# A change to a kernel

A Trainium2 kernel in raw Bass. Each change is traced through the code before it is run; then its result is given, and at the end why.

## The kernel

This version passes the check below. Parts that the changes do not touch are left out, as marked.

~~~python
from contextlib import ExitStack
import concourse.bass as bass
from concourse import mybir
ALU = mybir.AluOpType
ACT = mybir.ActivationFunctionType
F32 = mybir.dt.float32
I32 = mybir.dt.int32
BF16 = mybir.dt.bfloat16
AX_X = mybir.AxisListType.X
P = 128
D = 64
DEG = 32
QUADS = P // DEG
OCT = 8
PAIRS = OCT // 2
OCTS_PER_IT = P // (QUADS * OCT)
RING = 8
ROW = 2 * D
MASKED = -3.0e38
FLT_MAX = 3.4028234663852886e38
EPS = 1e-5
SAMPLES = 625
HALF = 7
CHUNK = 7
L_SCORES = 2
L_SOFTMAX = 3
L_NORM = 4
L_ATTEND = 5
L_H2 = 6
L_FF = 6
L_PMA = 7
L_BACK = 8
L_MASK2 = 11
L_SEED = 12
L_SEED_T = 13
L_WEIGHTS = 14
L_POOL = 15
L_DEC1 = 16
L_DEC2 = 17
L_OUT = 18
L_Y = 19
class Step:
    def __init__(self, group, at, octets):
        self.group, self.at, self.looped, self.octets = group, at, not isinstance(group, int), octets
    def octet(self, lag):
        return self.group * 8 + (self.at - lag)
    def batch(self, lag):
        return self.group * 4 + (self.at - lag) // 2
    def iteration(self, lag):
        return self.group * 2 + (self.at - lag) // 4
    def round(self, lag):
        return self.group + (self.at - lag) // RING
    def slot(self, lag, n):
        return (self.at - lag) % n
    def has(self, lag):
        return self.looped or 0 <= self.at - lag < self.octets
    def has_batch(self, lag):
        return (self.at - lag) % 2 == 0 and (self.looped or 0 <= self.at - lag < self.octets)
    def has_iteration(self, lag):
        return (self.at - lag) % 4 == 0 and (self.looped or 0 <= self.at - lag < self.octets)
def wait(eng, sem, count):
    if isinstance(count, int) and count <= 0:
        return
    eng.wait_ge(sem, count)
def wait_apart(eng, sem, count, passed):
    if isinstance(count, int) and count <= 0:
        return
    eng.wait_ge(sem, count)
    if not isinstance(count, int):
        eng.sem_inc(passed, 1)
def gnn_kernel(nc, a, out):
    x, src, dst = a["x"], a["src"], a["dst"]
    w = {k[len("L0_gnn_"):]: v for k, v in a.items() if k.startswith("L0_gnn_")}
    N, E = x.shape[0], src.shape[0]
    ITS = -(-N // P)
    NPAD = ITS * P
    LAST = N - (ITS - 1) * P
    OCTETS = ITS * OCTS_PER_IT
    WINDOW = E // SAMPLES
    CHUNKS = ITS // CHUNK
    assert x.shape[1] == D and SAMPLES * WINDOW == E and ITS % (2 * HALF) == 0 and ITS % (2 * CHUNK) == 0
    SEARCHES = ITS // HALF
    LOOP_FROM = L_Y + 1
    GROUPS = (OCTETS - LOOP_FROM) // RING - 2
    LOOP_TO = LOOP_FROM + RING * GROUPS
    END = OCTETS + L_Y
    EARLY = (LOOP_TO - 1 - L_Y) // OCTS_PER_IT + 1
    NORM_PARTS = 7
    PARTS = [(EARLY * i // NORM_PARTS, EARLY * (i + 1) // NORM_PARTS) for i in range(NORM_PARTS)] + [(EARLY, ITS)]
    assert LOOP_TO + 1 + 2 * NORM_PARTS < END
    with ExitStack() as ctx:
        def sb(name, shape, dt=F32):
            return ctx.enter_context(nc.sbuf_tensor(name, shape, dt))
        def sem(name):
            return ctx.enter_context(nc.semaphore(name))
        table = nc.dram_tensor("node_table", (NPAD, ROW), F32).ap()
        dst_rows = dst.rearrange("(r n) -> r n", n=WINDOW)
        dst_samples = nc.dram_tensor("dst_samples", (1, SAMPLES), I32).ap()
        src_padded = nc.dram_tensor("src_padded", (E + D, 1), I32).ap()
        gathered_all = sb("gathered", [P, max(RING * OCT * ROW, 2 * HALF * WINDOW)])
        gathered = gathered_all[:, 0:RING * OCT * ROW].rearrange("p (s n) -> p s n", s=RING)
        probs_diag = sb("probs_diag", [P, 2, 2 * OCT, P])
        qT = sb("qT", [P, 4, 512])
        avT = sb("avT", [P, 2, 512])
        hT = sb("hT", [P, RING, 512])
        h2 = sb("h2", [P, 2, 512])
        xb = sb("xb", [P, 2, 512])
        xp = sb("xp", [P, 2, 512])
        xp_rows = sb("xp_rows", [P, RING, 512])
        empty = sb("empty", [P, 512])
        consts = sb("consts", [P, 512])
# ... lines 112 to 137 left out
        ident = sb("ident", [P, P])
# ... lines 139 to 146 left out
        node_f = sb("node_f", [P, ITS])
        eps = sb("eps", [P, 1])
        wtab = sb("wtab", [D + 1, ROW])
        wlin = sb("wlin", [D, D])
        ff_diag = sb("ff_diag", [P, P])
        pma_diag = sb("pma_diag", [P, P])
        vo_diag = sb("vo_diag", [P, P])
        seed_u = sb("seed_u", [P, 38])
        mats = {n: sb(n, [D, D]) for n in ("enc_out", "p_out", "p_ff", "d_out", "d_ff", "wvo2", "wvo3")}
        borrowed = probs_diag[:, :, :, :].rearrange("p b t n -> p (b t n)")
        wraw = borrowed[0:D + 1, 0:3 * D]
        p_in = borrowed[0:D, 3 * D:6 * D]
        d_in = borrowed[0:D, 6 * D:9 * D]
        wqT = borrowed[0:D, 9 * D:10 * D + 1]
        wkT = borrowed[0:D, 11 * D:12 * D]
        wvT2, wo2, wkT2, wide, wv23 = (
            borrowed[0:D, i * D:(i + 2) * D].rearrange("p (a b) -> p a b", a=2) for i in range(12, 22, 2))
        cols = sb("cols", [P, 24])
        COLS = ["b_lin", "ff_b", "pma_b", "seed", "bq2", "bk2", "bv2", "bo2", "bff2", "bv3", "bo3", "bff3",
                "qs", "b1", "b3", "c2", "bv1", "bo1"]
        col = {n: i for i, n in enumerate(COLS)}
        def c_(n, rows_=D):
            return cols[0:rows_, col[n]:col[n] + 1]
# ... lines 170 to 179 left out
        hflat = hT[:, :, :].rearrange("p s n -> p (s n)")
        trow = hflat[:, 0:2 * CHUNK * ROW].rearrange("p (b n) -> p b n", b=2)
        xflat = xp_rows[:, :, :].rearrange("p s n -> p (s n)")
        src_win = xflat[:, 0:2 * HALF * DEG].bitcast(I32).rearrange("p (h n) -> p h n", h=2)
        src_slots = xflat[:, 2 * HALF * DEG:4 * HALF * DEG].bitcast(I32).rearrange(
            "p (h n) -> p h n", h=2)
        spare = 2 * CHUNK * ROW
        flags2 = [hflat[:, spare + i * WINDOW:spare + (i + 1) * WINDOW] for i in range(2)]
        flags1 = [hflat[:, spare + 2 * WINDOW:spare + 2 * WINDOW + SAMPLES],
                  probs[:, :, :].rearrange("p s n -> p (s n)")[:, 0:SAMPLES]]
        xin = qT[:, :, :].rearrange("p s n -> p (s n)")[:, 0:2 * CHUNK * D].rearrange(
            "p (b t n) -> p b t n", b=2, t=CHUNK)
        xinT = avT[:, :, :].rearrange("p s n -> p (s n)")[0:D, 0:CHUNK * P]
        nodeT = h2[:, :, :].rearrange("p s n -> p (s n)")[0:D + 1, 0:CHUNK * P]
        samples = xb[:, :, :].rearrange("p s n -> p (s n)")[:, 0:SAMPLES].bitcast(I32)
        ps = ctx.enter_context(nc.psum_tensor("ps", [P, 8, 512], F32))
        B_Q, B_HX, B_S, B_AV, B_FF, B_POOL, B_SEED = 0, 1, 2, 4, 5, 6, 7
        ps_scores = ps[:, B_S:B_S + 2, :].rearrange("p h n -> p (h n)").rearrange("p (h n) -> p h n", h=2)[:, :, 0:256]
        ps_slots = ps_scores.rearrange("p h (t j) -> p h t j", j=DEG)
        ps_iota = ps[:, B_S, 256:256 + DEG]
        ps_seed = ps[:, B_SEED, 0:P]
        ps_seedT = ps[:, B_POOL, P:2 * P]
        ps_fin = ps[:, B_POOL, 2 * P:3 * P]
        psf = ps[:, :, :].rearrange("p b n -> p (b n)")
        ps_xT = psf[0:D, 0:CHUNK * P]
        ps_node = psf[0:D, 1024:1024 + CHUNK * P]
        ps_row = psf[:, 2048:2048 + CHUNK * ROW]
        w_in = sem("w_in")
        samples_out = sem("samples_out")
        samples_in = sem("samples_in")
        pad_out = sem("pad_out")
        x_in = [sem("x_in0"), sem("x_in1")]
        tab_out = [sem("tab_out0"), sem("tab_out1")]
# ... lines 213 to 226 left out
        t_rowc = sem("t_rowc")
# ... lines 228 to 244 left out
        q_ps = sem("q_ps")
        q_sb = sem("q_sb")
        h_ps = sem("h_ps")
        h_sb = sem("h_sb")
        s_ps = sem("s_ps")
        av_ps = sem("av_ps")
        av_sb = sem("av_sb")
        vo_ps = sem("vo_ps")
        h2_sb = sem("h2_sb")
        ff_ps = sem("ff_ps")
        xb_sb = sem("xb_sb")
        pma_ps = sem("pma_ps")
        xp_sb = sem("xp_sb")
        back_ps = sem("back_ps")
# ... lines 259 to 268 left out
        p_diag = sem("p_diag")
# ... lines 270 to 299 left out
        def steps(eng, body):
            for t in range(LOOP_FROM):
                body(Step(0, t, OCTETS))
            with eng.Fori(0, GROUPS) as group:
                for k in range(RING):
                    body(Step(group, LOOP_FROM + k, OCTETS))
            for t in range(LOOP_TO, END + 1):
                body(Step(0, t, OCTETS))
        WEIGHT_LOADS = []
        def vec(name, lo=0, hi=D):
            return w[name][lo:hi].rearrange("(n o) -> n o", o=1)
        def load(dst_ap, src_ap):
            WEIGHT_LOADS.append((dst_ap, src_ap))
# ... lines 313 to 339 left out
        DIAG_LOADS = [(ff_diag[0:D, 0:D], w["enc_ff_w"]), (ff_diag[D:P, D:P], w["enc_ff_w"]),
                      (pma_diag[0:D, 0:D], w["pma_lin_w"]), (pma_diag[D:P, D:P], w["pma_lin_w"])]
        ALL_WEIGHTS = 16 * (len(WEIGHT_LOADS) + len(DIAG_LOADS))
        ROWS_PER_PART = 14
        ROW_PARTS = ITS // ROWS_PER_PART
        @block.sync
        def _(sp):
# ... lines 347 to 355 left out
            sp.wait_ge(samples_out, 16)
            sp.dma_start(samples, dst_samples.broadcast_to((P, SAMPLES))).then_inc(samples_in, 16)
            for d_, s_ in WEIGHT_LOADS[early:]:
                sp.dma_start(d_, s_).then_inc(w_in, 16)
# ... lines 360 to 362 left out
            def load_chunk(c, b):
                sp.dma_start(xin[:, b], x[bass.ds(c * (CHUNK * P), CHUNK * P), :].rearrange(
                    "(t p) d -> p t d", p=P)).then_inc(x_in[b], 16)
            def store_chunk(c, b):
                sp.dma_start(table[bass.ds(c * (CHUNK * P), CHUNK * P), :].rearrange("(t p) n -> p t n", p=P),
                             trow[:, b].rearrange("p (t n) -> p t n", t=CHUNK)).then_inc(tab_out[b], 16)
            load_chunk(0, 0)
            load_chunk(1, 1)
            with sp.Fori(0, CHUNKS // 2 - 2) as g:
                for b in range(2):
                    sp.wait_ge(t_rowc, g * 2 + (b + 1))
                    store_chunk(g * 2 + b, b)
                    load_chunk(g * 2 + (b + 2), b)
            sp.wait_ge(t_rowc, CHUNKS - 3)
            store_chunk(CHUNKS - 4, 0)
            load_chunk(CHUNKS - 2, 0)
            sp.wait_ge(t_rowc, CHUNKS - 2)
            store_chunk(CHUNKS - 3, 1)
            base = (CHUNKS - 1) * CHUNK * P
            sp.dma_start(xin[0:LAST, 1, CHUNK - 1], x[N - LAST:N, :]).then_inc(x_tail, 16)
            sp.wait_ge(x_tail, 16)
            sp.dma_start(xin[:, 1, 0:CHUNK - 1], x[base:N - LAST, :].rearrange("(t p) d -> p t d", p=P)
                         ).then_inc(x_in[1], 16)
            for b in range(2):
                sp.wait_ge(t_rowc, CHUNKS - 1 + b)
                store_chunk(CHUNKS - 2 + b, b)
            sp.wait_ge(dve_zero, 2)
# ... lines 390 to 417 left out
        ROWS_LOADED = 16 * (QUADS * ROW_PARTS + sum(1 for q in range(QUADS) if LAST > q * DEG))
        @block.gpsimd
        def _(pool):
# ... lines 421 to 424 left out
            pool.wait_ge(pool_zero, 4)
            def one_where_zero(view, pattern, base, mult=1):
                nc.gpsimd.affine_select(out=view, in_=view, compare_op=ALU.not_equal, fill=1.0, base=base,
                                        pattern=pattern, channel_multiplier=mult).then_inc(pool_cst, 1)
            one_where_zero(ident[:, :], [[-1, P]], 0)
            one_where_zero(shift[:, 0, :], [[-1, P]], -1)
# ... lines 431 to 436 left out
            def gather_windows(table_ap, size, index, target, h, landed):
                for t in range(HALF):
                    pool.indirect_dma_start(
                        out=target[:, h, t * size:(t + 1) * size], out_offset=None, in_=table_ap,
                        in_offset=bass.IndirectOffsetOnAxis(ap=index[:, h, t:t + 1], axis=0),
                    ).then_inc(landed[h], 16)
# ... lines 443 to 452 left out
            for h in range(2):
                pool.wait_ge(sidx_ready, SEARCHES - 1 + h)
                gather_windows(src_padded, DEG, sidx, src_win, h, swin_in)
            pool.wait_ge(idx_ready, RING)
            pool.wait_ge(tab_out[0], 16 * (CHUNKS // 2))
            pool.wait_ge(tab_out[1], 16 * (CHUNKS // 2))
            def step(s):
                if not s.has(0):
                    return
                wait_apart(pool, av_ps, s.octet(RING - 1), pool_passed)
                wait_apart(pool, idx_ready, s.octet(-1), pool_passed)
                for t in range(OCT):
                    pool.indirect_dma_start(
                        out=gathered[:, s.slot(0, RING), t * ROW:(t + 1) * ROW], out_offset=None, in_=table,
                        in_offset=bass.IndirectOffsetOnAxis(ap=idx[:, s.slot(0, RING), t:t + 1], axis=0),
                    ).then_inc(g_in[s.slot(0, RING)], 16)
            steps(pool, step)
        @block.tensor
        def _(pe):
            pe.wait_ge(w_in, ALL_WEIGHTS)
            pe.wait_ge(prep, 1)
            pe.transpose(ps[0:D, 0, 0:D + 1], wraw[:, 0:D], ident[0:D + 1, 0:D + 1]).then_inc(prep_pe, 1)
            pe.transpose(ps[0:D, 1, 0:D], wraw[0:D, D:2 * D], ident[0:D, 0:D]).then_inc(prep_pe, 1)
            pe.transpose(ps[0:D, 2, 0:D], wraw[0:D, 2 * D:3 * D], ident[0:D, 0:D]).then_inc(prep_pe, 1)
            pe.transpose(ps[0:D, 3, 0:D], p_in[:, D:2 * D], ident[0:D, 0:D]).then_inc(prep_pe, 1)
            pe.matmul(ps[0:D, 4, 0:1], p_in[:, 0:D], c_("seed"), start=True, stop=True).then_inc(prep_pe, 1)
            pe.transpose(ps[0:D, 5, 0:D], p_in[:, 2 * D:3 * D], ident[0:D, 0:D]).then_inc(prep_pe, 1)
            pe.transpose(ps[0:D, 6, 0:D], d_in[:, 2 * D:3 * D], ident[0:D, 0:D]).then_inc(prep_pe, 1)
            pe.wait_ge(prep, 2)
            def both(t):
                return t.rearrange("p a b -> p (a b)")
            pe.matmul(ps[0:D + 1, 0, 0:D], wqT, wkT, start=True, stop=True).then_inc(prep_pe, 1)
            pe.matmul(ps[:, 1, 0:D], both(wvT2), mats["enc_out"][:, :], start=True, stop=True).then_inc(prep_pe, 1)
            pe.matmul(ps[:, 2, 0:1], both(wo2), c_("bv1"), start=True, stop=True).then_inc(prep_pe, 1)
            pe.matmul(ps[:, 3, 0:1], both(wkT2), c_("qs"), start=True, stop=True).then_inc(prep_pe, 1)
            pe.matmul(ps[:, 4, 0:1], both(wide), c_("bk2"), start=True, stop=True).then_inc(prep_pe, 1)
            pe.matmul(ps[0:D, 5, 0:1], mats["p_out"][:, :], c_("bv2"), start=True, stop=True).then_inc(prep_pe, 1)
            pe.matmul(ps[0:D, 6, 0:1], mats["d_out"][:, :], c_("bv3"), start=True, stop=True).then_inc(prep_pe, 1)
            pe.matmul(ps[0:D, 7, 0:D], wv23[:, 0, :], mats["p_out"][:, :], start=True, stop=True).then_inc(prep_pe, 1)
            pe.matmul(ps[0:D, 7, D:2 * D], wv23[:, 1, :], mats["d_out"][:, :], start=True, stop=True
                      ).then_inc(prep_pe, 1)
            pe.wait_ge(prep, 3)
            with pe.Fori(0, CHUNKS // 2) as g:
                for b in range(2):
                    n = g * 2 + (b + 1)
                    wait_apart(pe, x_in[b], g * 16 + 16, pe_passed)
                    for t in range(CHUNK):
                        mm = pe.transpose(ps_xT[:, t * P:(t + 1) * P], xin[:, b, t, :], ident[:, :])
                    mm.then_inc(t_xT, 1)
                    wait_apart(pe, t_xTc, n, pe_passed)
                    pe.matmul(ps_node[:, 0:512], wlin[:, :], xinT[:, 0:512], start=True, stop=True)
                    pe.matmul(ps_node[:, 512:CHUNK * P], wlin[:, :], xinT[:, 512:CHUNK * P], start=True, stop=True
                              ).then_inc(t_node, 1)
                    wait_apart(pe, t_nodec, n, pe_passed)
                    for t in range(CHUNK):
                        mm = pe.matmul(ps_row[:, t * ROW:(t + 1) * ROW], nodeT[:, t * P:(t + 1) * P], wtab[:, :],
                                       start=True, stop=True)
                    mm.then_inc(t_row, 1)
            pe.wait_ge(start_kept, SEARCHES)
            pe.wait_ge(t_rowc, CHUNKS)
            pe.matmul(ps[:, 0, 0:ITS], shift[:, 0, :], starts[:, 0:ITS], start=True, stop=False)
            pe.matmul(ps[:, 0, 0:ITS], shift[:, 1, :], starts[:, 1:ITS + 1], start=False, stop=True
                      ).then_inc(shifted, 1)
            pe.wait_ge(counted, 1)
            for q in range(QUADS):
                pe.matmul(ps[:, 1, q * P:q * P + ITS], seed_perm[:, q, :], counts[:, :], start=True, stop=True)
            pe.matmul(ps[:, 2, 0:ITS], pool_perm, counts[:, :], start=True, stop=True).then_inc(permuted, 1)
            pe.wait_ge(counts_read, 1)
            def turn(s, c, bank):
                for p in range(PAIRS):
                    lo = 2 * p * ROW + c
                    mm = pe.transpose(ps[:, bank, p * P:(p + 1) * P],
                                      gathered[:, s.slot(0, RING), lo:lo + 2 * ROW - 1:2], ident[:, :])
                return mm
            def step(s):
                if s.has(0):
                    wait(pe, q_sb, s.octet(0))
                    pe.wait_ge(g_in[s.slot(0, RING)], s.round(0) * (16 * OCT) + 16 * OCT)
                    turn(s, 0, B_Q).then_inc(q_ps, 1)
                    if s.has(L_BACK + 1):
# ... lines 533 to 545 left out
                    fin_op(s, L_OUT, hid2_ok, ps_fin[0:D, :], mats["d_ff"], hid2)
                if s.has_iteration(L_WEIGHTS):
                    wait(pe, p2_norm, s.iteration(L_WEIGHTS) + 1)
                    pe.transpose(ps_seedT, scores2[:, :], ident[:, :]).then_inc(seedT_ps, 1)
                if s.has(L_ATTEND):
                    if s.slot(L_ATTEND, 2) == 0:
                        wait(pe, p_diag, s.batch(L_ATTEND) * 4 + 4)
                    wait(pe, h2_sb, s.octet(L_ATTEND))
                    for p in range(PAIRS):
                        for h in range(2):
                            lo = (2 * p + h) * ROW + 1
                            mm = pe.matmul(ps[D * h:D * h + D, B_AV, p * P:(p + 1) * P],
                                           gathered[:, s.slot(L_ATTEND, RING), lo:lo + ROW - 1:2],
                                           probs_diag[:, s.slot(L_ATTEND, 4) // 2,
                                                      OCT * h + PAIRS * s.slot(L_ATTEND, 2) + p, :],
                                           start=True, stop=True)
                    mm.then_inc(av_ps, 1)
                if s.has_batch(L_SCORES):
                    wait(pe, p_norm, s.batch(L_SCORES))
                    wait(pe, q_sb, s.octet(L_SCORES - 2))
                    wait_apart(pe, h_sb, s.octet(L_SCORES - 2), pe_passed)
                    for par in range(2):
                        for p in range(PAIRS):
                            for q in range(QUADS):
                                for h in range(2):
                                    lo = p * P + DEG * q
                                    hi = D * h
                                    mm = pe.matmul(
# ... lines 574 to 577 left out
                                        start=True, stop=True)
                    mm.then_inc(s_ps, 1)
                if s.has_iteration(L_POOL):
                    wait(pe, weights2_ok, s.iteration(L_POOL) + 1)
                    wait(pe, y_ok, s.iteration(L_POOL))
                    wait(pe, back_sb, s.octet(L_POOL - OCTS_PER_IT))
                    for c in range(OCTS_PER_IT):
                        mm = pe.matmul(ps[DEG * c:DEG * c + DEG, B_POOL, :],
                                       weights2[:, c].rearrange("p t a -> p (t a)"),
                                       xp_rows[:, (s.slot(L_POOL, RING) + c) % RING, :], start=True, stop=True)
                    mm.then_inc(pool_ps, 1)
                if s.has(L_FF):
                    wait(pe, xp_sb, s.octet(L_FF))
                    wait(pe, h2_sb, s.octet(L_FF - 1))
                    pe.matmul(ps[:, B_FF, :], ff_diag[:, :], h2[:, s.slot(L_FF, 2), :], start=True, stop=True
                              ).then_inc(ff_ps, 1)
                if s.has(L_ATTEND):
                    wait(pe, av_sb, s.octet(L_ATTEND - 1))
                    pe.matmul(ps[:, B_AV, :], vo_diag[:, :], avT[:, s.slot(L_ATTEND, 2), :], start=True, stop=True
                              ).then_inc(vo_ps, 1)
                if s.has_iteration(L_DEC1):
                    fin_op(s, L_DEC1, pooledT_ok, ps_fin[0:D, :], mats["wvo2"], pooledT)
                if s.has_iteration(L_DEC2):
                    fin_op(s, L_DEC2, pvec_ok, ps_fin[0:D, :], mats["wvo3"], pvec)
                if s.has_iteration(L_OUT):
                    if s.has_iteration(L_WEIGHTS):
                        wait(pe, weights2_ok, s.iteration(L_WEIGHTS) + 1)
                    fin_op(s, L_OUT, decr_ok, ps_fin[:, 0:D], decr, ident)
                if s.has(L_BACK):
# ... lines 607 to 611 left out
                    for p in range(PAIRS):
                        mm = pe.transpose(ps[:, B_HX, p * P:(p + 1) * P],
                                          xp[:, s.slot(L_BACK, 2), p * P:(p + 1) * P], ident[:, :])
                    mm.then_inc(back_ps, 1)
                    c = s.slot(L_BACK, OCTS_PER_IT)
                    if c == 0:
                        wait(pe, s2_sb, s.iteration(L_BACK))
                    for p in range(PAIRS):
                        mm = pe.matmul(ps_seed[DEG * c:DEG * c + DEG, :], seed_u[:, 6 - 2 * p:38 - 2 * p],
                                       xp[:, s.slot(L_BACK, 2), p * P:(p + 1) * P],
                                       start=(p == 0), stop=(p == PAIRS - 1))
                    mm.then_inc(seed_ps, 1)
            def fin_op(s, lag, ready, out_, lhs, rhs):
                wait_apart(pe, ready, s.iteration(lag) + 1, pe_passed)
                if rhs is ident:
                    mm = pe.transpose(out_, lhs[:, :], rhs[0:lhs.shape[0], 0:lhs.shape[0]])
                else:
                    mm = pe.matmul(out_, lhs[:, :], rhs[:, :], start=True, stop=True)
                mm.then_inc(fin_ps, 1)
            steps(pe, step)
        @block.scalar
        def _(act):
            def copy(o, i):
                return nc.scalar.activation(o, i, ACT.Copy)
            act.wait_ge(w_in, ALL_WEIGHTS)
            act.wait_ge(dve_zero, 1)
            def table_chunk(g, b):
                n = g * 2 + (b + 1)
                act.wait_ge(t_xT, n)
                copy(xinT, ps_xT).then_inc(t_xTc, 1)
                act.wait_ge(t_node, n)
                nc.scalar.activation(nodeT[0:D, :], ps_node, ACT.Identity, bias=c_("b_lin")).then_inc(t_nodec, 1)
                act.wait_ge(t_row, n)
                wait(act, tab_out[b], g * 16)
                copy(trow[:, b, :], ps_row).then_inc(t_rowc, 1)
            table_chunk(0, 0)
            table_chunk(0, 1)
            with act.Fori(1, CHUNKS // 2) as g:
                table_chunk(g, 0)
                table_chunk(g, 1)
            def step(s):
                if s.has(0):
                    act.wait_ge(q_ps, s.octet(-1))
                    wait(act, s_ps, s.batch(4) + 1)
                    copy(qT[:, s.slot(0, 4), :], ps[:, B_Q, :]).then_inc(q_sb, 1)
                    act.wait_ge(h_ps, s.octet(-1))
                    wait(act, h2_sb, s.octet(RING - 1))
                    copy(hT[:, s.slot(0, RING), :], ps[:, B_HX, :]).then_inc(h_sb, 1)
                if s.has_iteration(L_DEC2):
                    wait(act, fin_ps, s.iteration(L_DEC2) * 6 + 2)
                    nc.scalar.activation(hid1[:, :], ps_fin[0:D, :], ACT.Identity, bias=c_("b1")).then_inc(hid1_ok, 1)
                if s.has_iteration(L_OUT):
                    wait(act, fin_ps, s.iteration(L_OUT) * 6 + 4)
                    nc.scalar.activation(hid2[:, :], ps_fin[0:D, :], ACT.Identity, bias=c_("b3")).then_inc(hid2_ok, 1)
                if s.has_iteration(L_SEED_T):
                    wait(act, s2_diff, s.iteration(L_SEED_T) + 1)
                    nc.scalar.activation(scores2[:, :], scores2[:, :], ACT.Exp).then_inc(p2_exp, 1)
                if s.has(L_PMA):
                    act.wait_ge(pma_ps, s.octet(L_PMA - 1))
                    wait(act, seed_ps, s.octet(L_PMA + 1))
                    nc.scalar.activation(xp[:, s.slot(L_PMA, 2), :], ps[:, B_FF, :], ACT.Relu,
                                         bias=c_("pma_b", P)).then_inc(xp_sb, 1)
                if s.has(L_ATTEND):
                    act.wait_ge(av_ps, s.octet(L_ATTEND - 1))
                    wait(act, vo_ps, s.octet(L_ATTEND + 1))
                    copy(avT[:, s.slot(L_ATTEND, 2), :], ps[:, B_AV, :]).then_inc(av_sb, 1)
                if s.has_batch(L_SOFTMAX):
                    wait(act, s_diff, s.batch(L_SOFTMAX) + 1)
                    nc.scalar.activation(ps_scores, ps_scores, ACT.Exp).then_inc(p_exp, 1)
                if s.has_iteration(L_DEC1):
                    wait(act, fin_ps, s.iteration(L_DEC1) * 6 + 1)
                    copy(pooledT[:, :], ps_fin[0:D, :]).then_inc(pooledT_ok, 1)
                if s.has(L_BACK):
                    act.wait_ge(back_ps, s.octet(L_BACK - 1))
                    wait(act, pool_ps, s.iteration(L_BACK) - 1)
                    copy(xp_rows[:, s.slot(L_BACK, RING), :], ps[:, B_HX, :]).then_inc(back_sb, 1)
                if not s.looped and s.at == LOOP_TO + 2:
                    deviation(0, EARLY, 1)
            def deviation(lo, hi, n):
                act.wait_ge(ln_ok, 5 * n)
                nc.scalar.activation(lnv[:, 3, lo:hi], lnv[:, 2, lo:hi], ACT.Sqrt, bias=eps[:, 0:1], scale=1.0
                                     ).then_inc(ln_std, 1)
# ... lines 694 to 696 left out
        def _(dve):
            V = nc.vector
            chained = [0]
            def link(ins):
                chained[0] += 1
                ins.then_inc(dve_chain, 1)
                dve.wait_ge(dve_chain, chained[0])
            V.memset(ff_diag[:, :], 0.0)
            V.memset(pma_diag[:, :], 0.0)
            V.memset(vo_diag[:, :], 0.0)
            V.memset(wtab[:, :], 0.0)
            link(V.memset(nodeT[D:D + 1, :], 1.0))
            V.memset(xin[:, :, :, :], 0.0).then_inc(dve_zero, 1)
            V.memset(seed_u[:, :], 0.0)
            V.memset(starts[:, ITS:ITS + 1], float(E))
            V.memset(eps[:, :], EPS)
# ... lines 713 to 716 left out
            def rows_of_group(g, h):
                for t in range(HALF):
                    wait(dve, sampled, g * HALF + (t - 1))
                    V.tensor_scalar(flags1[(h * HALF + t) % 2], samples, node_f[:, bass.ds(g * HALF + t, 1)], None, ALU.is_lt, ALU.add,
                                    accum_out=count1[:, h, t:t + 1]).then_inc(sampled, 1)
                dve.wait_ge(sampled, g * HALF + HALF)
                V.tensor_scalar(row_f[:, h, :], count1[:, h, :], -1.0, 0.0, ALU.add, ALU.max).then_inc(row_ok, 1)
                dve.wait_ge(row_ok, g + 1)
                V.tensor_copy(win_idx[:, h, :], row_f[:, h, :]).then_inc(win_idx_ready, 1)
            def starts_of_group(g, h, rounds):
                dve.wait_ge(win_in[h], rounds * (16 * HALF) + 16 * HALF)
                for t in range(HALF):
                    wait(dve, searched, g * HALF + (t - 1))
                    V.tensor_scalar(flags2[(h * HALF + t) % 2], windows[:, h, t * WINDOW:(t + 1) * WINDOW],
                                    node_f[:, bass.ds(g * HALF + t, 1)], None, ALU.is_lt, ALU.add,
                                    accum_out=below[:, h, t:t + 1]).then_inc(searched, 1)
                dve.wait_ge(searched, g * HALF + HALF)
                V.scalar_tensor_tensor(start_f[:, h, :], row_f[:, h, :], float(WINDOW), below[:, h, :],
                                       ALU.mult, ALU.add).then_inc(start_ok, 1)
                dve.wait_ge(start_ok, g + 1)
                V.tensor_copy(sidx[:, h, :], start_f[:, h, :]).then_inc(sidx_ready, 1)
                V.tensor_copy(starts[:, bass.ds(g * HALF, HALF)], start_f[:, h, :]).then_inc(start_kept, 1)
            def indices_of_group(g, h, rounds):
                dve.wait_ge(swin_in[h], rounds * (16 * HALF) + 16 * HALF)
                V.transpose(src_slots[:, h, :], src_win[:, h, :]).then_inc(src_turned, 1)
                wait_apart(dve, src_turned, g + 1, dve_passed)
                V.tensor_copy(idx_all[:, bass.ds(g * (HALF * DEG), HALF * DEG)], src_slots[:, h, :]
                              ).then_inc(src_kept, 1)
# ... lines 745 to 747 left out
            marked = [0]
            def mark(ins):
                marked[0] += 1
                ins.then_inc(prep, 1)
                dve.wait_ge(prep, marked[0])
            starts_of_group(0, 0, 0)
            rows_of_group(2, 0)
            dve.wait_ge(w_in, ALL_WEIGHTS)
            dve.wait_ge(pool_cst, 2 + 3 + 2 * QUADS)
            V.tensor_reduce(quad_of[:, :], ident[:, :].rearrange("p (a j) -> p a j", j=DEG), AX_X, ALU.add)
            V.tensor_reduce(tile_of[:, :], ident[:, :].rearrange("p (c t a) -> p t c a", c=QUADS, t=OCT),
                            mybir.AxisListType.XY, ALU.add)
            mark(V.tensor_copy(wtab[0:D, 1:ROW:2], ident[0:D, 0:D]))
            for t in (wo2[:, 0, :], wo2[:, 1, :]):
                V.tensor_copy(t, mats["enc_out"][:, :])
            starts_of_group(1, 1, 0)
            indices_of_group(0, 0, 0)
            dve.wait_ge(prep_pe, 7)
            V.tensor_copy(wqT, ps[0:D, 0, 0:D + 1])
            V.tensor_copy(wkT, ps[0:D, 1, 0:D])
            for i in range(2):
                V.tensor_copy(wvT2[:, i, :], ps[0:D, 2, 0:D])
                V.tensor_copy(wkT2[:, i, :], ps[0:D, 3, 0:D])
                V.tensor_copy(wv23[:, i, :], ps[0:D, 5 + i, 0:D])
            link(V.tensor_scalar(c_("qs"), ps[0:D, 4, 0:1], c_("bq2"), D ** -0.5, ALU.add, ALU.mult))
            mark(V.tensor_copy(wide.rearrange("p a b -> p (a b)"), c_("qs").broadcast_to((D, P))))
            rows_of_group(3, 1)
            dve.wait_ge(prep_pe, 16)
            V.tensor_scalar(wtab[:, 0:ROW:2], ps[0:D + 1, 0, 0:D], D ** -0.5, None, ALU.mult)
            V.tensor_copy(vo_diag[0:D, 0:D], ps[0:D, 1, 0:D])
            V.tensor_copy(vo_diag[D:P, D:P], ps[D:P, 1, 0:D])
            V.tensor_tensor(c_("bo1", P), ps[:, 2, 0:1], c_("bo1", P), ALU.add)
            V.tensor_copy(seed_u[0:D, 6:7], ps[0:D, 3, 0:1])
            V.tensor_copy(seed_u[D:P, 7:8], ps[D:P, 3, 0:1])
            V.tensor_copy(c_("c2", P), ps[:, 4, 0:1])
            V.tensor_tensor(c_("b3"), ps[0:D, 6, 0:1], c_("bo3"), ALU.add)
            link(V.tensor_tensor(c_("b1"), ps[0:D, 5, 0:1], c_("bo2"), ALU.add))
# ... lines 785 to 800 left out
            V.tensor_copy(idx[:, :, :].rearrange("p s t -> p (s t)"), idx_all[:, 0:RING * OCT]
                          ).then_inc(idx_ready, RING)
            dve.wait_ge(shifted, 1)
            V.tensor_tensor(counts[:, :], ps[:, 0, 0:ITS], starts[:, 0:ITS], ALU.subtract).then_inc(counted, 1)
# ... lines 805 to 811 left out
            V.tensor_copy(ps_iota, iota_j[:, :])
            V.tensor_scalar(nonempty[:, :], ps[:, 2, 0:ITS], 0.0, None, ALU.is_gt).then_inc(counts_read, 1)
            dve.wait_ge(counts_read, 1)
            indices_of_group(SEARCHES - 1, 1, SEARCHES // 2 - 1)
            dve.wait_ge(src_kept, SEARCHES)
            def by_slot(ap):
                return ap.rearrange("p (t j) -> p t j", j=DEG)
            iota_slots = iota_j[:, :].unsqueeze(1).broadcast_to((P, 2, DEG))
            def step(s):
                if s.has(L_H2):
                    wait(dve, vo_ps, s.octet(L_H2 - 1))
                    wait(dve, ff_ps, s.octet(L_H2 + 1))
                    V.scalar_tensor_tensor(h2[:, s.slot(L_H2, 2), :], ps[:, B_AV, :], c_("bo1", P),
                                           hT[:, s.slot(L_H2, RING), :], ALU.add, ALU.add).then_inc(h2_sb, 1)
                if s.has_batch(L_SOFTMAX):
                    n = s.batch(L_SOFTMAX)
                    dve.wait_ge(s_ps, n + 1)
                    V.tensor_tensor(
                        empty[:, :].rearrange("p (h t j) -> p h t j", h=2, j=DEG),
                        ps_iota.unsqueeze(1).unsqueeze(1).broadcast_to((P, 2, OCT, DEG)),
                        count_slot[:, bass.ds(n * 16, 16)].rearrange("p (t h) -> p h t", h=2).unsqueeze(3).broadcast_to(
                            (P, 2, OCT, DEG)), ALU.is_ge).then_inc(mask_ok, 1)
                    dve.wait_ge(mask_ok, n + 1)
                    V.scalar_tensor_tensor(ps_scores, empty[:, :].rearrange("p (h n) -> p h n", h=2), MASKED, ps_scores,
                                           ALU.mult, ALU.add).then_inc(s_sb, 1)
                if s.has_iteration(L_Y):
                    y_rows(s)
# ... lines 839 to 856 left out
                if s.has_batch(L_SOFTMAX):
                    dve.wait_ge(s_top, n + 1)
                    V.tensor_tensor(ps_slots, ps_slots,
                                    top[:, :].rearrange("p (h t) -> p h t", h=2).unsqueeze(3).broadcast_to(
                                        (P, 2, OCT, DEG)), ALU.subtract).then_inc(s_diff, 1)
                if s.has_batch(L_NORM):
                    dve.wait_ge(p_sum, n + 1)
                    V.reciprocal(share[:, :], total[:, :]).then_inc(p_share, 1)
                if s.has_batch(L_NORM):
                    dve.wait_ge(p_share, n + 1)
                    V.tensor_tensor(pr.rearrange("p (h t j) -> p h t j", h=2, j=DEG), ps_slots,
                                    share[:, :].rearrange("p (h t) -> p h t", h=2).unsqueeze(3).broadcast_to(
                                        (P, 2, OCT, DEG)), ALU.mult).then_inc(p_norm, 1)
                    dve.wait_ge(p_norm, n + 1)
                    wait(dve, av_ps, s.octet(L_NORM + 2))
                    to_diagonal(s, pr, 0, QUADS // 2)
                if s.has_iteration(L_DEC2):
                    m = s.iteration(L_DEC2)
                    wait(dve, fin_ps, m * 6 + 3)
                    V.scalar_tensor_tensor(pvec[:, :], ps_fin[0:D, :], c_("bff2"), hid1[:, :], ALU.add, ALU.max
                                           ).then_inc(pvec_ok, 1)
                if s.has_iteration(L_OUT):
                    out_rows(s)
                if s.has_iteration(L_WEIGHTS):
                    wait(dve, seedT_ps, s.iteration(L_WEIGHTS) + 1)
                    wait(dve, pool_ps, s.iteration(L_WEIGHTS))
                    V.tensor_tensor(
# ... lines 884 to 886 left out
                        quad_of[:, :].unsqueeze(1).unsqueeze(1).broadcast_to((P, OCTS_PER_IT, OCT, QUADS)),
                        ALU.mult).then_inc(weights2_ok, 1)
                part = -1 if s.looped else s.at - (LOOP_TO + 1)
                if part == 0:
# ... lines 891 to 895 left out
                    wait(dve, ff_ps, s.octet(L_FF - 1))
                    wait(dve, pma_ps, s.octet(L_FF + 1))
                    V.scalar_tensor_tensor(xb[:, s.slot(L_FF, 2), :], ps[:, B_FF, :], c_("ff_b", P),
                                           h2[:, s.slot(L_FF, 2), :], ALU.add, ALU.max).then_inc(xb_sb, 1)
                if part >= 0:
                    norm_scale(part)
                if s.has_batch(L_NORM):
                    to_diagonal(s, pr, QUADS // 2, QUADS)
                if s.has_iteration(L_MASK2):
                    m = s.iteration(L_MASK2)
                    wait(dve, s2_sb, m)
                    V.tensor_tensor(empty2[:, :].rearrange("p (a j) -> p a j", j=DEG),
                                    iota_j[:, :].unsqueeze(1).broadcast_to((P, QUADS, DEG)),
                                    count_seed[:, bass.ds(m, 1), :].rearrange("p m a -> p (m a)").unsqueeze(2)
                                    .broadcast_to((P, QUADS, DEG)), ALU.is_ge).then_inc(m2_cmp, 1)
                    dve.wait_ge(m2_cmp, m + 1)
                    V.tensor_scalar(empty2[:, :], empty2[:, :], MASKED, None, ALU.mult).then_inc(m2_ok, 1)
                if s.has_iteration(L_SEED):
                    m = s.iteration(L_SEED)
# ... lines 915 to 930 left out
                if s.has_iteration(L_POOL):
# ... lines 932 to 939 left out
                    V.tensor_reduce(pooled[:, :], pool_part[:, :].rearrange("p (t d) -> p d t", d=D), AX_X, ALU.add
                                    ).then_inc(pooled_ok, 1)
                if s.has(0):
                    if s.looped or 1 <= s.at <= OCTETS - RING:
                        dve.wait_ge(g_in[s.slot(1, RING)], s.round(1) * (16 * OCT) + 16 * OCT)
                        V.tensor_copy(idx[:, s.slot(1, RING), :], idx_all[:, bass.ds(s.octet(1 - RING) * OCT, OCT)]
                                      ).then_inc(idx_ready, 1)
            def to_diagonal(s, pr, first, last):
                for q in range(first, last):
                    lo = DEG * q
                    V.transpose(probs_diag[lo:lo + DEG, s.slot(L_NORM, 4) // 2, :, lo:lo + DEG],
                                pr[lo:lo + DEG, :].rearrange("p (t j) -> p t j", j=DEG)).then_inc(p_diag, 1)
            def out_rows(s):
                m = s.iteration(L_OUT)
                if s.has_iteration(L_WEIGHTS):
                    dve.wait_ge(seedT_ps, s.iteration(L_WEIGHTS) + 1)
                dve.wait_ge(fin_ps, m * 6 + 5)
                V.scalar_tensor_tensor(dec[:, :], ps_fin[0:D, :], c_("bff3"), hid2[:, :], ALU.add, ALU.max
                                       ).then_inc(dec_ok, 1)
                dve.wait_ge(dec_ok, m + 1)
                V.tensor_scalar(decr[:, :], dec[:, :], 0.0, FLT_MAX, ALU.max, ALU.min).then_inc(decr_ok, 1)
            def y_rows(s):
                if s.at == L_Y:
                    dve.wait_ge(rows_in, ROWS_LOADED)
                m = s.iteration(L_Y)
                dve.wait_ge(fin_ps, m * 6 + 6)
                row = rows[:, bass.ds(m, 1), :].rearrange("p m d -> p (m d)")
                V.scalar_tensor_tensor(row, ps_fin[:, 0:D], nonempty[:, bass.ds(m, 1)], row, ALU.mult, ALU.add
                                       ).then_inc(y_ok, 1)
                dve.wait_ge(y_ok, m + 1)
                V.bn_stats(stats[:, bass.ds(m, 1), :].rearrange("p m n -> p (m n)"), row).then_inc(stats_ok, 1)
            def moments(lo, hi, before):
                dve.wait_ge(stats_ok, hi)
# ... lines 973 to 977 left out
                dve.wait_ge(ln_ok, done + 3)
                V.scalar_tensor_tensor(half, half, D / 4.0, half, ALU.mult, ALU.mult).then_inc(ln_ok, 1)
                V.tensor_scalar(mean, mean, 0.5, None, ALU.mult)
                dve.wait_ge(ln_ok, done + 4)
                link(V.tensor_tensor(var, var, half, ALU.add))
                V.tensor_scalar(var, var, 1.0 / D, None, ALU.mult).then_inc(ln_ok, 1)
            def by_row(part, i):
                lo, hi = PARTS[part]
                return lnv[:, i, lo:hi].unsqueeze(2).broadcast_to((P, hi - lo, D))
            def norm_shift(part):
                lo, hi = PARTS[part]
                if lo in (0, EARLY):
                    first, last = (0, EARLY) if lo == 0 else (EARLY, ITS)
                    dve.wait_ge(ln_std, 1 if lo == 0 else 2)
                    V.reciprocal(lnv[:, 4, first:last], lnv[:, 3, first:last]).then_inc(ln_inv, 1)
                V.tensor_tensor(rows[:, lo:hi, :], rows[:, lo:hi, :], by_row(part, 0), ALU.subtract
                                ).then_inc(ln_shifted, 1)
            def norm_scale(part):
                lo, hi = PARTS[part]
                dve.wait_ge(ln_inv, 1 if lo < EARLY else 2)
                dve.wait_ge(ln_shifted, part + 1)
                V.tensor_tensor(rows[:, lo:hi, :], rows[:, lo:hi, :], by_row(part, 4), ALU.mult).then_inc(normed, 1)
            steps(dve, step)
            moments(EARLY, ITS, 1)
            norm_shift(NORM_PARTS)
            norm_scale(NORM_PARTS)
_OUT = (12500, 64)
def kernel(**inputs):
# ... lines 1006 to 1010 left out
    for name, value in inputs.items():
        arr = np.ascontiguousarray(value)
        arrays[f"in_{name}"] = arr
        args[name] = nc.dram_tensor(f"in_{name}", arr.shape, mybir.dt.from_np(arr.dtype), kind="ExternalInput").ap()
    out = nc.dram_tensor("out_rows", _OUT, F32, kind="ExternalOutput").ap()
# ... lines 1016 to 1019 left out
~~~

## The check

Each version is built for the chip and then run in the instruction-level simulator with its race detector on. The run must end, and the outputs must be finite and agree with the reference within bounds. A version can fail by a data race, a semaphore race, a deadlock, NaN or inf, wrong values, a read of memory that it has not written, or a refusal by the build. The simulator fills memory that was never written with NaN and refuses most reads of bytes that still belong to an earlier tile. The race detector takes semaphore waits and drains, with what follows from them, as order. Queue order serves between TensorE's matmuls and transposes, except in the row-tile case below; on another engine it does not order a compute instruction's write after an earlier compute instruction's read, whatever the distance. It also counts as data races, when nothing orders them, two engines on one PSUM bank and 32-partition quadrant, reads included; two matmuls from different row tiles of one tiling mode into one bank and quadrant; and two Pool instructions in which different Q7 cores both read or both write the same 16 partitions, the cores being counted from each operand's start partition. A wait on an engine's compute instruction covers its earlier compute instructions. Most reads of SBUF or PSUM bytes last written under another tensor's name are refused, padding included.

## Change 1, to the kernel above

~~~diff
--- before.py
+++ after.py
@@ -15,7 +15,7 @@
 PAIRS = OCT // 2
 OCTS_PER_IT = P // (QUADS * OCT)
 RING = 8
-ROW = 2 * D
+ROW = 3 * D
 MASKED = -3.0e38
 FLT_MAX = 3.4028234663852886e38
 EPS = 1e-5
@@ -101,7 +101,7 @@
         gathered = gathered_all[:, 0:RING * OCT * ROW].rearrange("p (s n) -> p s n", s=RING)
         probs_diag = sb("probs_diag", [P, 2, 2 * OCT, P])
         qT = sb("qT", [P, 4, 512])
-        avT = sb("avT", [P, 2, 512])
+        xT_chunk = sb("xT_chunk", [D, CHUNK * P])
         hT = sb("hT", [P, RING, 512])
         h2 = sb("h2", [P, 2, 512])
         xb = sb("xb", [P, 2, 512])
@@ -150,7 +150,6 @@
         wlin = sb("wlin", [D, D])
         ff_diag = sb("ff_diag", [P, P])
         pma_diag = sb("pma_diag", [P, P])
-        vo_diag = sb("vo_diag", [P, P])
         seed_u = sb("seed_u", [P, 38])
         mats = {n: sb(n, [D, D]) for n in ("enc_out", "p_out", "p_ff", "d_out", "d_ff", "wvo2", "wvo3")}
         borrowed = probs_diag[:, :, :, :].rearrange("p b t n -> p (b t n)")
@@ -185,11 +184,11 @@
             "p (h n) -> p h n", h=2)
         spare = 2 * CHUNK * ROW
         flags2 = [hflat[:, spare + i * WINDOW:spare + (i + 1) * WINDOW] for i in range(2)]
-        flags1 = [hflat[:, spare + 2 * WINDOW:spare + 2 * WINDOW + SAMPLES],
+        flags1 = [xp[:, :, :].rearrange("p s n -> p (s n)")[:, 0:SAMPLES],
                   probs[:, :, :].rearrange("p s n -> p (s n)")[:, 0:SAMPLES]]
         xin = qT[:, :, :].rearrange("p s n -> p (s n)")[:, 0:2 * CHUNK * D].rearrange(
             "p (b t n) -> p b t n", b=2, t=CHUNK)
-        xinT = avT[:, :, :].rearrange("p s n -> p (s n)")[0:D, 0:CHUNK * P]
+        xinT = xT_chunk[:, :]
         nodeT = h2[:, :, :].rearrange("p s n -> p (s n)")[0:D + 1, 0:CHUNK * P]
         samples = xb[:, :, :].rearrange("p s n -> p (s n)")[:, 0:SAMPLES].bitcast(I32)
         ps = ctx.enter_context(nc.psum_tensor("ps", [P, 8, 512], F32))
@@ -203,7 +202,7 @@
         psf = ps[:, :, :].rearrange("p b n -> p (b n)")
         ps_xT = psf[0:D, 0:CHUNK * P]
         ps_node = psf[0:D, 1024:1024 + CHUNK * P]
-        ps_row = psf[:, 2048:2048 + CHUNK * ROW]
+        ps_row = ps[:, 4:8, 0:2 * ROW]
         w_in = sem("w_in")
         samples_out = sem("samples_out")
         samples_in = sem("samples_in")
@@ -248,8 +247,6 @@
         h_sb = sem("h_sb")
         s_ps = sem("s_ps")
         av_ps = sem("av_ps")
-        av_sb = sem("av_sb")
-        vo_ps = sem("vo_ps")
         h2_sb = sem("h2_sb")
         ff_ps = sem("ff_ps")
         xb_sb = sem("xb_sb")
@@ -505,7 +502,7 @@
                               ).then_inc(t_node, 1)
                     wait_apart(pe, t_nodec, n, pe_passed)
                     for t in range(CHUNK):
-                        mm = pe.matmul(ps_row[:, t * ROW:(t + 1) * ROW], nodeT[:, t * P:(t + 1) * P], wtab[:, :],
+                        mm = pe.matmul(ps_row[:, t // 2, t % 2 * ROW:(t % 2 + 1) * ROW], nodeT[:, t * P:(t + 1) * P], wtab[:, :],
                                        start=True, stop=True)
                     mm.then_inc(t_row, 1)
             pe.wait_ge(start_kept, SEARCHES)
@@ -522,7 +519,7 @@
                 for p in range(PAIRS):
                     lo = 2 * p * ROW + c
                     mm = pe.transpose(ps[:, bank, p * P:(p + 1) * P],
-                                      gathered[:, s.slot(0, RING), lo:lo + 2 * ROW - 1:2], ident[:, :])
+                                      gathered[:, s.slot(0, RING), lo:lo + 2 * ROW - 2:3], ident[:, :])
                 return mm
             def step(s):
                 if s.has(0):
@@ -553,9 +550,9 @@
                     wait(pe, h2_sb, s.octet(L_ATTEND))
                     for p in range(PAIRS):
                         for h in range(2):
-                            lo = (2 * p + h) * ROW + 1
+                            lo = (2 * p + h) * ROW + 2
                             mm = pe.matmul(ps[D * h:D * h + D, B_AV, p * P:(p + 1) * P],
-                                           gathered[:, s.slot(L_ATTEND, RING), lo:lo + ROW - 1:2],
+                                           gathered[:, s.slot(L_ATTEND, RING), lo:lo + ROW - 2:3],
                                            probs_diag[:, s.slot(L_ATTEND, 4) // 2,
                                                       OCT * h + PAIRS * s.slot(L_ATTEND, 2) + p, :],
                                            start=True, stop=True)
@@ -591,10 +588,6 @@
                     wait(pe, h2_sb, s.octet(L_FF - 1))
                     pe.matmul(ps[:, B_FF, :], ff_diag[:, :], h2[:, s.slot(L_FF, 2), :], start=True, stop=True
                               ).then_inc(ff_ps, 1)
-                if s.has(L_ATTEND):
-                    wait(pe, av_sb, s.octet(L_ATTEND - 1))
-                    pe.matmul(ps[:, B_AV, :], vo_diag[:, :], avT[:, s.slot(L_ATTEND, 2), :], start=True, stop=True
-                              ).then_inc(vo_ps, 1)
                 if s.has_iteration(L_DEC1):
                     fin_op(s, L_DEC1, pooledT_ok, ps_fin[0:D, :], mats["wvo2"], pooledT)
                 if s.has_iteration(L_DEC2):
@@ -643,7 +636,9 @@
                 nc.scalar.activation(nodeT[0:D, :], ps_node, ACT.Identity, bias=c_("b_lin")).then_inc(t_nodec, 1)
                 act.wait_ge(t_row, n)
                 wait(act, tab_out[b], g * 16)
-                copy(trow[:, b, :], ps_row).then_inc(t_rowc, 1)
+                pairs = CHUNK // 2
+                copy(trow[:, b, 0:2 * pairs * ROW].rearrange("p (k n) -> p k n", k=pairs), ps_row[:, 0:pairs, :])
+                copy(trow[:, b, 2 * pairs * ROW:CHUNK * ROW], ps_row[:, pairs, 0:ROW]).then_inc(t_rowc, 1)
             table_chunk(0, 0)
             table_chunk(0, 1)
             with act.Fori(1, CHUNKS // 2) as g:
@@ -671,10 +666,6 @@
                     wait(act, seed_ps, s.octet(L_PMA + 1))
                     nc.scalar.activation(xp[:, s.slot(L_PMA, 2), :], ps[:, B_FF, :], ACT.Relu,
                                          bias=c_("pma_b", P)).then_inc(xp_sb, 1)
-                if s.has(L_ATTEND):
-                    act.wait_ge(av_ps, s.octet(L_ATTEND - 1))
-                    wait(act, vo_ps, s.octet(L_ATTEND + 1))
-                    copy(avT[:, s.slot(L_ATTEND, 2), :], ps[:, B_AV, :]).then_inc(av_sb, 1)
                 if s.has_batch(L_SOFTMAX):
                     wait(act, s_diff, s.batch(L_SOFTMAX) + 1)
                     nc.scalar.activation(ps_scores, ps_scores, ACT.Exp).then_inc(p_exp, 1)
@@ -703,7 +694,6 @@
                 dve.wait_ge(dve_chain, chained[0])
             V.memset(ff_diag[:, :], 0.0)
             V.memset(pma_diag[:, :], 0.0)
-            V.memset(vo_diag[:, :], 0.0)
             V.memset(wtab[:, :], 0.0)
             link(V.memset(nodeT[D:D + 1, :], 1.0))
             V.memset(xin[:, :, :, :], 0.0).then_inc(dve_zero, 1)
@@ -757,7 +747,7 @@
             V.tensor_reduce(quad_of[:, :], ident[:, :].rearrange("p (a j) -> p a j", j=DEG), AX_X, ALU.add)
             V.tensor_reduce(tile_of[:, :], ident[:, :].rearrange("p (c t a) -> p t c a", c=QUADS, t=OCT),
                             mybir.AxisListType.XY, ALU.add)
-            mark(V.tensor_copy(wtab[0:D, 1:ROW:2], ident[0:D, 0:D]))
+            mark(V.tensor_copy(wtab[0:D, 1:ROW:3], ident[0:D, 0:D]))
             for t in (wo2[:, 0, :], wo2[:, 1, :]):
                 V.tensor_copy(t, mats["enc_out"][:, :])
             starts_of_group(1, 1, 0)
@@ -773,9 +763,8 @@
             mark(V.tensor_copy(wide.rearrange("p a b -> p (a b)"), c_("qs").broadcast_to((D, P))))
             rows_of_group(3, 1)
             dve.wait_ge(prep_pe, 16)
-            V.tensor_scalar(wtab[:, 0:ROW:2], ps[0:D + 1, 0, 0:D], D ** -0.5, None, ALU.mult)
-            V.tensor_copy(vo_diag[0:D, 0:D], ps[0:D, 1, 0:D])
-            V.tensor_copy(vo_diag[D:P, D:P], ps[D:P, 1, 0:D])
+            V.tensor_scalar(wtab[:, 0:ROW:3], ps[0:D + 1, 0, 0:D], D ** -0.5, None, ALU.mult)
+            V.tensor_copy(wtab[0:D, 2:ROW:3], ps[0:D, 1, 0:D])
             V.tensor_tensor(c_("bo1", P), ps[:, 2, 0:1], c_("bo1", P), ALU.add)
             V.tensor_copy(seed_u[0:D, 6:7], ps[0:D, 3, 0:1])
             V.tensor_copy(seed_u[D:P, 7:8], ps[D:P, 3, 0:1])
@@ -819,7 +808,7 @@
             iota_slots = iota_j[:, :].unsqueeze(1).broadcast_to((P, 2, DEG))
             def step(s):
                 if s.has(L_H2):
-                    wait(dve, vo_ps, s.octet(L_H2 - 1))
+                    wait(dve, av_ps, s.octet(L_H2 - 1))
                     wait(dve, ff_ps, s.octet(L_H2 + 1))
                     V.scalar_tensor_tensor(h2[:, s.slot(L_H2, 2), :], ps[:, B_AV, :], c_("bo1", P),
                                            hT[:, s.slot(L_H2, RING), :], ALU.add, ALU.add).then_inc(h2_sb, 1)
~~~

### Trace

1. Hunks in order.
- `ROW` 128 → 192: widens `gathered`, `table`, `wtab`, `trow`, `spare`.
- `avT` is replaced by `xT_chunk` [64, 896], the new home of `xinT`; `vo_diag` is removed.
- `flags1[0]` moves from `hT` to `xp`.
- `ps_row` becomes `ps[:, 4:8, 0:384]`, banks 4–7; it was banks 4–5.
- Semaphores `av_sb` and `vo_ps` are removed.
- PE row matmuls are re-indexed; gathered slices get stride 3; the vo matmul is removed.
- ACT row copy is split in two; the `avT` copy is removed.
- DVE: `wtab` columns 0/1/2 mod 3; the vo product goes into column 2; the h2 step waits on `av_ps`.

2. Sizes. `gathered` is 8·8·192 = 12288 floats (48 KiB), up 16 KiB unless the window term was already larger. `avT` (4 KiB) and `vo_diag` (0.5 KiB) go, and `xT_chunk` adds 3.5 KiB, so the net is at most about +15 KiB. The total cannot be formed because allocations at lines 112–137 and 139–146 are left out. The printed tensors plus sizes implied by use (`rows` 24.5 KiB, `idx_all` about 12 KiB, `count_slot` about 6 KiB) come to somewhere near 190–195 KiB. The Trainium skill's SBUF page gives about 208 KiB usable per partition, so space is likely but not proved.

3. Does `hT` still hold the aliases? It has 4096 floats. `trow` takes 2·7·192 = 2688 and `flags2` adds 2·WINDOW, which fits for WINDOW up to 704. If E is at most 400000 (32 for each of 12500 nodes), WINDOW is at most 640: 2688 + 1280 = 3968. `flags1[0]` needs 625 of the 1024 floats in `xp`. It fits.

4. Is `xp` free for scratch? DVE writes it in `rows_of_group`. The first printed ACT write to `xp` follows `act.wait_ge(pma_ps, ...)`; the pma product uses `xb`, whose increment on DVE comes after all the searches. The two alternating flag buffers keep their `sampled` waits. No printed reader consumes the flags.

5. Row matmuls. t = 0 writes bank 4 columns 0–191; t = 1 bank 4 columns 192–383; t = 5 bank 6 columns 192–383; t = 6 bank 7 columns 0–191. No output crosses a bank. Each is a single `start=True, stop=True` matmul, so clearing the bank's bits on the second half leaves the data of the first. `ps_xT` uses banks 0–1 and `ps_node` banks 2–3, so the new banks do not overlap them.

6. ACT copies. pairs = 3: the first copy takes [P, 3, 384] into `trow` 0–1151, the second takes [P, 192] into 1152–1343. Order in the table is t·192, as `store_chunk` assumes. Only the second increments `t_rowc`, and a wait on it covers the first, so counts stay one per chunk. For the next chunk, PE waits `t_nodec` n, and that ACT instruction follows both copies of chunk n−1: no overwrite or bank conflict.

7. Banks 6 and 7 are new in the table loop. Prep leaves results in `ps[0:D, 6, 0:1]` and `ps[0:D, 7, 0:2*D]`. PE enters the loop after `pe.wait_ge(prep, 3)`. The bank 6 read for `b3` precedes the `link` on `b1`, and the `prep` increment to 3 is later still, so that read is ordered. The bank 7 reads and the third mark lie in left-out lines 785–800; their order cannot be read here. The later uses of those banks follow `pe.wait_ge(t_rowc, CHUNKS)`.

8. Stride slices. `turn`: p = 0, c = 0 gives 0:382:3, 128 elements, the second node starting at element 64 = column 192. p = 3, c = 1 gives 1153:1535:3, last index 1534. Attend: first lo = 2, 2:192:3, 64 elements; last lo = 7·192+2 = 1346, last index 1535 of 1536. All lie inside a slot with unchanged shapes. Column 0 is q and column 1 is h, as before.

9. Are the values the same? Formerly `vo_diag` as lhsT computed out[o] = Σ vo[i,o]·av[i]. Now `wtab[i, 2+3o] = vo[i,o]`, so a table row holds Σ nodeT[i]·vo[i,o], and the probability-weighted sum follows. Projection and weighted sum commute. Row D of the value columns is left at the 0.0 memset, matching the old path with no bias there, and `bo1` is still added in h2. The `wtab` memset is followed by a `link` wait, the three column writes are disjoint, and PE reads after `prep` 3.

10. h2 needs the attended octet. At step t, h2 handles j = t−6 and waits `av_ps >= j+1`: attend(j) is done. Attend(j+1) waits `h2_sb >= j+1` before rewriting bank 4, so PE and DVE never meet there. At the start j = 0 waits for 1; the last octet has the same pattern. No cycle appears: attend(j) needs h2(j−1), which needs attend(j−1).

11. What went with `vo_ps`? It sat after `L_FF` in PE's step, so it also told DVE that the relu of octet j−2 was done. Does h2(j), writing slot j mod 2, still follow the xb(j−2) read of that slot by DVE itself? Attend(j) waits `h2_sb >= j`. h2(j−1) is in DVE step j+5 and xb(j−2) in step j+4, earlier. The wait on `h2_sb` covers that earlier read, and `av_ps` returns it to DVE. PE's read is covered by the kept wait `ff_ps >= j−1`.

12. `hT` for h2: scores waited `h_sb`, attend follows the scores through `p_diag`, so `av_ps` carries the ACT write to DVE. ACT's refill of the slot waits `h2_sb >= t−7`, the octet eight back.

13. What went with `av_sb`? It told PE that ACT had passed the q, h and relu work of the step. `L_FF` earlier in the same step still waits `xp_sb >= t−6`, the relu(t−7) of ACT step t, which follows the q, h, `hid1` and `hid2` copies. Back transposes into `B_HX` thus stay after ACT's h read even if left-out lines 607–611 add nothing. `L_FF` is present at every step with `L_BACK` until t−6 reaches OCTETS, later than attend ended.

14. ACT lost its waits on `av_ps` and `vo_ps`. Its remaining writes carry their own, among them `qT` on `s_ps`, `hT` on `h2_sb`, `xp` on `seed_ps`, `xp_rows` on `pool_ps`. Pool refills `gathered` after `av_ps >= t−7`, with attend(t−8) the last reader of that slot. `probs_diag` reuse waits `av_ps >= t−6`, covering octets t−8 and t−7.

15. Weighing. No printed fault was found. The riskiest new access is DVE's h2 write with the shorter `av_ps` wait; `wait(pe, h2_sb, s.octet(L_ATTEND))` closes it. Remaining doubts are the unseen bank 7 reads of prep and the SBUF total, neither of which the printed lines turn into a failure. The forecast is a pass.

Verdict before the run: it passes the check (chance of passing: 83 in 100).

### Result

The version passed the check. It also gave the right result on a Trainium2 chip.

## Why change 1 passed

A near version failed with a data race:

~~~text
PsumBankConflict: PSUM bank conflict (core 0): PE WRITE(ps) and the earlier PE WRITE(ps) both use PSUM bank 4, partitions 0-31, and nothing orders them: the earlier instruction is PE instruction #424 and engine PE is only synchronized with PE instructions through #351. PSUM collision: two Tensor Engine matmuls from different row tiles (stationary operands at SBUF partitions 0 and 32, tiling mode 32x64) write the same PSUM bank quadrant (partitions 0-63 and 0-63) without ordering. The PE array runs different row tiles of one tiling mode concurrently; on trn2 this is NRT error 1004 (PSUM_COLLISION) at 4 or more fp32 columns per matmul and silently wrong sums at 1-2 columns.
[cut]
~~~

From that version to this one (the hunks that bear on the fault; 13 others are left out):

~~~diff
--- before.py
+++ after.py
@@ -100,8 +100,7 @@
         gathered_all = sb("gathered", [P, max(RING * OCT * ROW, 2 * HALF * WINDOW)])
         gathered = gathered_all[:, 0:RING * OCT * ROW].rearrange("p (s n) -> p s n", s=RING)
-        prep_area = sb("prep_area", [P, 2048])
-        probsT = sb("probsT", [P, 2, 512])
+        probs_diag = sb("probs_diag", [P, 2, 2 * OCT, P])
         qT = sb("qT", [P, 4, 512])
-        avT = sb("avT", [P, 2, 512])
+        xT_chunk = sb("xT_chunk", [D, CHUNK * P])
         hT = sb("hT", [P, RING, 512])
         h2 = sb("h2", [P, 2, 512])
@@ -551,16 +547,14 @@
                 if s.has(L_ATTEND):
                     if s.slot(L_ATTEND, 2) == 0:
-                        wait(pe, p_diag, s.batch(L_ATTEND) + 1)
+                        wait(pe, p_diag, s.batch(L_ATTEND) * 4 + 4)
                     wait(pe, h2_sb, s.octet(L_ATTEND))
                     for p in range(PAIRS):
                         for h in range(2):
-                            lo = (2 * p + h) * ROW + 1
-                            for q in range(QUADS):
-                                row = DEG * q
-                                tile_ = (OCT * h + PAIRS * s.slot(L_ATTEND, 2) + p) * DEG
-                                mm = pe.matmul(ps[D * h:D * h + D, B_AV, p * P + row:p * P + row + DEG],
-                                               gathered[row:row + DEG, s.slot(L_ATTEND, RING), lo:lo + ROW - 1:2],
-                                               probsT[row:row + DEG, s.slot(L_ATTEND, 4) // 2, tile_:tile_ + DEG],
-                                               start=True, stop=True)
+                            lo = (2 * p + h) * ROW + 2
+                            mm = pe.matmul(ps[D * h:D * h + D, B_AV, p * P:(p + 1) * P],
+                                           gathered[:, s.slot(L_ATTEND, RING), lo:lo + ROW - 2:3],
+                                           probs_diag[:, s.slot(L_ATTEND, 4) // 2,
+                                                      OCT * h + PAIRS * s.slot(L_ATTEND, 2) + p, :],
+                                           start=True, stop=True)
                     mm.then_inc(av_ps, 1)
                 if s.has_batch(L_SCORES):
@@ -823,5 +809,5 @@
             def step(s):
                 if s.has(L_H2):
-                    wait(dve, vo_ps, s.octet(L_H2 - 1))
+                    wait(dve, av_ps, s.octet(L_H2 - 1))
                     wait(dve, ff_ps, s.octet(L_H2 + 1))
                     V.scalar_tensor_tensor(h2[:, s.slot(L_H2, 2), :], ps[:, B_AV, :], c_("bo1", P),
@@ -873,5 +859,5 @@
                     dve.wait_ge(p_norm, n + 1)
                     wait(dve, av_ps, s.octet(L_NORM + 2))
-                    V.transpose(probsT[:, s.slot(L_NORM, 4) // 2, :], pr).then_inc(p_diag, 1)
+                    to_diagonal(s, pr, 0, QUADS // 2)
                 if s.has_iteration(L_DEC2):
                     m = s.iteration(L_DEC2)
@@ -903,4 +889,6 @@
                 if part >= 0:
                     norm_scale(part)
+                if s.has_batch(L_NORM):
+                    to_diagonal(s, pr, QUADS // 2, QUADS)
                 if s.has_iteration(L_MASK2):
                     m = s.iteration(L_MASK2)
@@ -946,4 +934,9 @@
                         V.tensor_copy(idx[:, s.slot(1, RING), :], idx_all[:, bass.ds(s.octet(1 - RING) * OCT, OCT)]
                                       ).then_inc(idx_ready, 1)
+            def to_diagonal(s, pr, first, last):
+                for q in range(first, last):
+                    lo = DEG * q
+                    V.transpose(probs_diag[lo:lo + DEG, s.slot(L_NORM, 4) // 2, :, lo:lo + DEG],
+                                pr[lo:lo + DEG, :].rearrange("p (t j) -> p t j", j=DEG)).then_inc(p_diag, 1)
             def out_rows(s):
                 m = s.iteration(L_OUT)
~~~

The change could most easily have broken in attend and its hand-over to `h2`. With the `vo_diag` product and its waits gone, attend's result in `B_AV` is read directly. `wait(dve, av_ps, s.octet(L_H2 - 1))` orders DVE's read after attend, and `wait(pe, h2_sb, s.octet(L_ATTEND))` orders the next write after that read. The value path holds because `wtab` columns 2 mod 3 apply the same projection before the weighted sum.

Within attend, each matmul reads all 128 partitions: `gathered[:, ...]` against `probs_diag[:, ...]`, so there is one row tile. The near version looped over `q` with `gathered[row:row + DEG, ...]` and `probsT[row:row + DEG, ...]`. Its K=32 matmuls started at partitions 0 and 32 and wrote bank 4, partitions 0-63, with no wait between them. That fits the message's "32x64" tiling; the pair is likely `h` = 0 with `q` = 0 and 1. Disjoint columns do not help.

The deciding rule, that different row tiles of one tiling mode may not write one bank and quadrant unordered, is in both the message and the Trainium skill's PSUM page. The full-height form needs zeros off the diagonal of `probs_diag`; their writer is not printed. `* 4 + 4` matches the four `p_diag` increments per batch.

The trace in hindsight. Steps 10 and 11 decided it: `av_ps` reaching j+1 before h2(j), and `h2_sb` reaching j+1 before attend(j+1), recount correctly, as do the slice ends 1534 and 1535 in step 8. The trace did not test the row-tile rule on attend, which the change leaves satisfied.

Step 2's "190–195 KiB" and step 3's edge count of at most 400000 were guesses, since those sizes are not printed. Step 4's link from `xb` to `pma_ps` and step 7's bank 7 reads rested on left-out lines. The pass settles the space total and, for the checker, the ordering of the prep reads and of the `xp` scratch; the chip run gave the right result.

To carry over. When a matmul stage is removed or its operands re-sliced, retrace every order its semaphores carried. Check also that unordered matmuls into one PSUM bank and quadrant do not come from different row tiles of one tiling mode, even at disjoint columns.
